# A change to a kernel

A Trainium2 kernel in raw Bass. Each change is traced through the code before it is run; then its result is given, and at the end why.

## The inputs

From the reference program:

~~~python
kernel_name = 'mk_prb_d1_jaxref_r8_77c25b'
~~~

The reference program's inputs, by name, type and shape:

~~~text
L0_attn_source: float32 [32, 256, 128]
L0_attn_Wq: float32 [16, 128, 64]
L0_attn_bq: float32 [16, 64]
L0_attn_Wk: float32 [16, 128, 64]
L0_attn_bk: float32 [16, 64]
L0_attn_Wv: float32 [16, 128, 64]
L0_attn_bv: float32 [16, 64]
L0_attn_Wc: float32 [1024, 128]
L0_attn_bc: float32 [128]
L0_ffn_gate_w: float32 [8, 128]
L0_ffn_gate_b: float32 [8]
L0_ffn_w1: float32 [8, 256, 128]
L0_ffn_b1: float32 [8, 256]
L0_ffn_w3: float32 [8, 256, 128]
L0_ffn_b3: float32 [8, 256]
L0_ffn_w2: float32 [8, 128, 128]
L0_ffn_b2: float32 [8, 128]
L0_ffn_sw1: float32 [256, 128]
L0_ffn_sb1: float32 [256]
L0_ffn_sw3: float32 [256, 128]
L0_ffn_sb3: float32 [256]
L0_ffn_sw2: float32 [128, 128]
L0_ffn_sb2: float32 [128]
~~~

## The kernel

This version passes the check below. Parts that the changes do not touch are left out, as marked.

~~~python
from contextlib import ExitStack
import numpy as np
import concourse.bass as bass
from concourse import mybir
ALU = mybir.AluOpType
ACT = mybir.ActivationFunctionType
AX = mybir.AxisListType
F32 = mybir.dt.float32
F32R = mybir.dt.float32r
I32 = mybir.dt.int32
U32 = mybir.dt.uint32
P = 128
H, DK = 16, 64
PAIRS = H // 2
STEPS = PAIRS
E = 8
NE = E + 1
# ... lines 18 to 25 left out
R_PER_SEQ = STEPS - 2
def is_int(v):
    return isinstance(v, int)
def units_before(b):
    if is_int(b) and b <= FIRST_R:
        return 2 * b
    if is_int(b) and b > END_R:
        return 2 * FIRST_R + STEPS * (END_R - FIRST_R) + 2 * (b - END_R)
    return STEPS * b - (STEPS - 2) * FIRST_R
# ... lines 35 to 52 left out
class Unit:
    def __init__(self, b, s, end):
        if s < 0:
            b, s = b - 1, s + STEPS
        routing = not is_int(b) or FIRST_R <= b < END_R
        there = not is_int(b) or 0 <= b < end
        self.shared = there and s < 2
        self.routed = there and s >= 2 and routing
        self.there = self.shared or self.routed
        self.tt, self.j, self.b = s, s - 2, b
        self.q = s % 2
        if self.there:
            self.n = units_before(b) + s
        if self.routed:
            self.r = R_PER_SEQ * (b - FIRST_R) + self.j
def build(nc, source, Wq, bq, Wk, bk, Wv, bv, Wc, bc, gate_w, gate_b, w1, b1, w3, b3, w2, b2,
          sw1, sb1, sw3, sb3, sw2, sb2, out):
    B, L, D = source.shape
    assert D == P and L == 2 * P
    KT = L // P
    TILES = B * KT
# ... lines 74 to 78 left out
    SCALE = float(DK) ** -0.5
    QCOLS = [L - P * kt for kt in range(KT)]
    QOFF = [sum(QCOLS[:kt]) for kt in range(KT)]
    SW = sum(QCOLS)
    HALF_SEQS = B // HALVES
# ... lines 84 to 87 left out
    STATS_PARTS = [slice(0, 2 * GROUP * STATS_FIRST), slice(2 * GROUP * STATS_FIRST, TILES)]
# ... lines 89 to 92 left out
    xnT_dram = nc.dram_tensor("xnT_dram", (B, P, 2 * L), F32).ap()
    xn_dram = nc.dram_tensor("xn_dram", (TOKENS + P, P), F32).ap()
    sum_dram = nc.dram_tensor("sum_dram", (TOKENS + P, P), F32).ap()
    bias_dram = nc.dram_tensor("bias_dram", (NE, 2, 2 * P), F32).ap()
    slots_dram = [nc.dram_tensor(f"slots_dram{h}", (P * RT, 2), I32).ap() for h in range(HALVES)]
    ctx = ExitStack()
    with ctx:
        def sb(name, shape, dt=F32):
            return ctx.enter_context(nc.sbuf_tensor(name, shape, dt))
# ... lines 102 to 105 left out
        ident = sb("ident", [P, P])
        mask = sb("mask", [P, L])
        ones2 = sb("ones2", [P, P], F32R)
        before_f = sb("before_f", [P, P])
        before = sb("before", [P, P], F32R)
        ones = sb("ones", [P, P], F32R)
        zeros = sb("zeros", [P, P])
        wqkv = [sb(f"wqkv{part}", [P, 3, H * DK], F32R) for part in range(2)]
        w13 = [sb(f"w13{part}", [P, NE * 4 * P], F32R) for part in range(2)]
        w2T = sb("w2T", [P, NE * P])
        wc = sb("wc", [P, PAIRS, P])
        gateT = [sb(f"gateT{part}", [P, E], F32R) for part in range(2)]
        b13 = sb("b13", [P, NE * 4 * P])
        b2r = sb("b2r", [P, NE * P], F32R)
        bv_bb = sb("bv_bb", [P, H * DK])
        bqk = sb("bqk", [P, 2, PAIRS])
        gate_bb = sb("gate_bb", [P, E])
# ... lines 123 to 130 stand in the diff
        moments = sb("moments", [P, TILES, 2])
        rstd = sb("rstd", [P, TILES])
        xg = sb("xg", [P, 2, GROUP, P])
        xnT = [sb(f"xnT{part}", [P, 2, GROUP * P], F32R) for part in range(2)]
        logits = sb("logits", [P, TILES, E])
        first_key = sb("first_key", [P, E])
        restart = sb("restart", [P, E, HT])
        tile_no = sb("tile_no", [P, RT])
        token_no = sb("token_no", [P, TILES], I32)
        score = sb("score", [P, HT, E])
# ... lines 141 to 149 left out
        per_e_i = sb("per_e_i", [P, E], I32)
        end_cmp = raw[:, 3, 0:RT * E].rearrange("p (j e) -> p j e", e=E)
        slot_i = [sb(f"slot_i{k}", [P, HT], I32) for k in range(3)]
        slot_f = [sb(f"slot_f{k}", [P, HT]) for k in range(2)]
        pairs = sb("pairs", [P, HALVES, 2, HT, 2], I32)
        slot_row = sb("slot_row", [P, HALVES, 2, HT], U32)
        tile_e = sb("tile_e", [P, RT])
        tile_expert = sb("tile_expert", [P, HALVES * RT], I32)
        slots = sb("slots", [P, HALVES * RT, 2], I32)
        xT = [sb(f"xT{par}", [P, 2, L], F32R) for par in range(2)]
# ... lines 160 to 171 stand in the diff
        xuT = [sb(f"xuT{part}", [P, 2, P], F32R) for part in range(2)]
        hb = sb("hb", [P, 4 * P])
        hgl = sb("hgl", [P, 2, 2 * P])
        gmin = sb("gmin", [P, 2, P])
        lclip = sb("lclip", [P, 2, P])
        th = sb("th", [P, 2, P])
        tg = sb("tg", [P, 2, P])
# ... lines 179 to 184 stand in the diff
        zeroed = sem("zeroed")
        zeroed_dve = sem("zeroed_dve")
        consts = sem("consts")
        bias_raw_in = sem("bias_raw_in")
        bias_hi = sem("bias_hi")
        bias_lo = sem("bias_lo")
        bias_in = sem("bias_in")
        bias_ordered = sem("bias_ordered")
        bias_in_dram = sem("bias_in_dram")
        b13_in = [sem(f"b13_in_{name}") for name in ("shared", "routed")]
# ... lines 195 to 236 left out
        rdenom_done = sem("rdenom_done")
        v_proj = sem("v_proj")
        v_biased = sem("v_biased")
        v_scaled = sem("v_scaled")
        av_done = sem("av_done")
        heads_ready = sem("heads_ready")
# ... lines 243 to 247 left out
        xuT_done = sem("xuT_done")
        xuT_hi = sem("xuT_hi")
        xuT_lo = sem("xuT_lo")
# ... lines 251 to 257 left out
        a_ready = sem("a_ready")
        aT_done = sem("aT_done")
        aT_ready = sem("aT_ready")
# ... lines 261 to 266 left out
        def unit(b, s):
            return Unit(b, s, B)
        def group_at(b, s, late):
            if not is_int(b):
                return None
            k = STEPS * b + s - late
            g = k // 2 + 1
            return g if k >= 0 and k % 2 == 0 and g < GROUPS else None
        def half_at(b, s, late):
            if not is_int(b):
                return None
            for h in range(HALVES):
                if STEPS * b + s == 2 * (GROUPS // HALVES * (h + 1) - 2) + 3 + late:
# ... lines 280 to 285 left out
        def stats_at(b, s):
            k = STEPS * b + s if is_int(b) else 0
            return STATS_FIRST + k // 2 if k % 2 and k // 2 < GROUPS // 2 - STATS_FIRST else None
        w13_steps = (3, 4, 6, 11, 12, 14, 19, 20)
        def w13_at(b, s):
            return w13_steps.index(STEPS * b + s) if is_int(b) and STEPS * b + s in w13_steps else None
# ... lines 292 to 294 left out
        def normalise(eng, g):
            eng.wait_ge(rstd_done, 2 if g < 2 * STATS_FIRST else 4)
            eng.wait_ge(xg_in[g % 2], 16 * (g // 2 + 1))
            for t in range(GROUP):
                n = g * GROUP + t
                ins = eng.tensor_scalar(xg[:, g % 2, t, :], xg[:, g % 2, t, :], moments[:, n, 0:1], rstd[:, n:n + 1],
                                        ALU.subtract, ALU.mult)
            ins.then_inc(xn_done[g > 0], 1)
        block = ctx.enter_context(nc.Block())
        def main_loop(eng, sequence):
            for i in range(B // 2):
# ... lines 306 to 308 left out
        def _(sp):
# ... lines 310 to 312 left out
            raw13, raw2 = bias13_raw, bias2[0]
            for w, (routed, shared) in enumerate(((b1, sb1), (b3, sb3))):
                sp.dma_start(raw13[w * NE:w * NE + E, :], routed).then_inc(bias_raw_in, 16)
                sp.dma_start(raw13[w * NE + E:w * NE + NE, :], shared.rearrange("(a f) -> a f", a=1)).then_inc(bias_raw_in, 16)
            sp.dma_start(raw2[0:E, :], b2).then_inc(bias_raw_in, 16)
            sp.dma_start(raw2[E:NE, :], sb2.rearrange("(a f) -> a f", a=1)).then_inc(bias_raw_in, 16)
            for i, w in enumerate((Wq, Wk, Wv)):
                sp.dma_start(raw[:, i, :].rearrange("p (h k) -> p h k", h=H), w.rearrange("h d k -> d h k")).then_inc(raw_qkv_in, 16)
            def load_w13(e):
                for w, (routed, shared) in enumerate(((w1, sw1), (w3, sw3))):
                    src = routed[e] if e < E else shared
# ... lines 324 to 330 left out
            sp.dma_start(gate_bb[:, :], gate_b.rearrange("(a e) -> a e", a=1).to_broadcast([P, E])).then_inc(small_in, 16)
            for k, bias in enumerate((bc, sb2)):
                sp.dma_start(out_bias[:, k, :], bias.rearrange("(a e) -> a e", a=1).to_broadcast([P, P])).then_inc(small_in, 16)
            sp.dma_start(bv_bb[:, :], bv.rearrange("h k -> (h k)").rearrange("(a n) -> a n", a=1).to_broadcast([P, H * DK])).then_inc(small_in, 16)
            load_x(1)
            sp.wait_ge(bias_ordered, 1)
            for w in range(2):
                sp.dma_start(bias_dram[:, w, :], bias13[w * NE:(w + 1) * NE, :]).then_inc(bias_in_dram, 16)
            def spread_bias(e0, e1):
                src = bias_dram[e0:e1].rearrange("e w f -> (e w f)").rearrange("(a n) -> a n", a=1)
                sp.dma_start(b13[:, e0 * 4 * P:e1 * 4 * P], src.to_broadcast([P, (e1 - e0) * 4 * P])).then_inc(b13_in[e0 == 0], 16)
# ... lines 342 to 344 left out
            for part, row in enumerate((0, 32)):
                sp.dma_start(b2r[row:row + 1, :].bitcast(F32).rearrange("p (e d) -> p e d", e=NE), bias2[1 + part][:, :].bitcast(F32)).then_inc(bias_in, 16)
            sp.wait_ge(bias_in_dram, 32)
            spread_bias(E, NE)
# ... lines 349 to 354 left out
            def store_xnT(g):
                sp.wait_ge(xnT_lo, g + 1)
                for part in range(2):
                    n = GROUP // KT
                    dst = xnT_dram[g * n:(g + 1) * n].rearrange("s p (a l) -> p s a l", a=2)[:, :, part]
                    sp.dma_start(dst, xnT[part][:, g % 2].bitcast(F32).rearrange("p (s l) -> p s l", l=L)).then_inc(xnT_stored[g % 2], 16)
# ... lines 361 to 363 left out
            def copy_out(lo, hi):
                def rows(t):
                    return t[lo:hi].rearrange("(a r) d -> a (r d)", a=P)
                sp.dma_start(rows(out_rows), rows(sum_dram)).then_inc(out_stored, 16)
# ... lines 368 to 381 left out
            for b in range(FIRST_R):
                for s in range(STEPS):
# ... lines 384 to 393 left out
                    if STEPS * b + s in range(6, 10):
                        init_sum(STEPS * b + s - 6)
                    if STEPS * b + s == 16:
# ... lines 397 to 404 left out
                sp.wait_ge(v_proj, PAIRS // 2 * (b + 1))
                g = (b + 2) // (GROUP // KT)
                sp.wait_ge(xnT_stored[g % 2], 32 * (g // 2 + 1))
                load_seq(b + 2, b % 2)
            def reload(i0, i1):
                with sp.Fori(i0, i1) as i:
                    for par in range(2):
                        sp.wait_ge(v_proj, PAIRS // 2 * (2 * i + par + 1))
# ... lines 413 to 422 left out
            reload(done_in // 2 + 1, B // 2 - 1)
            sp.wait_ge(added, 16 * (add_index_of_seq(END_R - 1) + 1))
            copy_out(TOKENS // HALVES, END_R * L)
            sp.wait_ge(added, 16 * (add_index_of_seq(B - 1) + 1))
            copy_out(END_R * L, TOKENS)
            sp.wait_ge(out_stored, 48)
        @block.gpsimd
        def _(pool):
            pool.memset(b2r[:, :].bitcast(F32), 0.0).then_inc(zeroed, 1)
            pool.memset(ident[:, :], 0.0).then_inc(zeroed, 1)
# ... lines 433 to 435 left out
            pool.affine_select(out=ident[:, :], in_=ident[:, :], compare_op=ALU.not_equal, fill=1.0, base=0,
# ... lines 437 to 462 left out
            def gather(u):
# ... lines 464 to 470 left out
                if not is_int(u.r) or u.r >= 2:
                    pool.wait_ge(xuT_done, u.r - 1)
# ... lines 473 to 475 left out
                pool.indirect_dma_start(out=xu[:, u.j % 2, :], out_offset=None, in_=xn_dram[:, :],
# ... lines 477 to 483 left out
            def add_tile(u):
# ... lines 485 to 487 left out
                pool.indirect_dma_start(out=sum_dram[:, :], out_offset=bass.IndirectOffsetOnAxis(ap=slot[:, u.j, 0:1].bitcast(U32), axis=0),
                                        in_=yu[:, u.q, :], in_offset=None, compute_op=ALU.add).then_inc(added, 16)
            def add_seq(b, par):
                pool.wait_ge(y_ready, b + 1)
                apart(pool)
                before_add(add_index_of_seq(b))
                pool.dma_start(sum_dram[bass.ds(b * L, L)].rearrange("(t p) d -> p t d", p=P), yout[par][:, :, :],
                               accum_op=ALU.add).then_inc(added, 16)
            def sequence(i, par):
                b = 2 * i + par
                for s in range(STEPS):
# ... lines 499 to 506 stand in the diff
                        add_tile(u)
                    if s == 3 and not (is_int(b) and b == 0):
                        add_seq(b - 1, 1 - par)
                    for part in range(2 * SCATTER_STEPS):
                        h = half_at(b, s, SCATTERS_LATE + part)
                        if h is not None:
                            scatter_slots(h, part, STEPS * (FIRST_R - b) - s + part)
            main_loop(pool, sequence)
            add_seq(B - 1, 1)
        @block.scalar
        def _(act):
# ... lines 518 to 521 left out
            def split_w13(e, bank):
                act.wait_ge(wT_done, 1 if e == E else e + 2)
                for w in range(2):
                    ins = act.activation(w13[0][:, (4 * e + 2 * w) * P:(4 * e + 2 * w + 2) * P].rearrange("p (two j) -> p two j", two=2),
                                         bank[:, 2 * P * w:2 * P * (w + 1)].rearrange("p (j two) -> p two j", two=2), ACT.Copy)
                ins.then_inc(wT_hi, 1)
            def halve_w2(e, n, bank, k):
                act.wait_ge(w2T_done, k)
                act.activation(w2T[:, e * P:(e + n) * P], bank[:, 0:n * P], ACT.Copy, scale=0.5).then_inc(w2T_ready, 1)
            def take_root(part):
                act.wait_ge(moments_done, part + 1)
                cols = STATS_PARTS[part]
                act.activation(rstd[:, cols], rstd[:, cols], ACT.Sqrt).then_inc(std_done, 1)
# ... lines 535 to 538 left out
            for i in range(3):
                act.activation(wqkv[0][:, i, :], raw[:, i, :], ACT.Copy).then_inc(qkv_hi, 1)
            split_w13(E, p_s[0])
            halve_w2(E, 1, p_h, 1)
            act.activation(gateT[0][:, :], p_h[:, P:P + E], ACT.Copy).then_inc(gate_hi, 1)
            def split_xnT(g):
                act.wait_ge(xnT_done, g + 1)
                if g >= 2:
                    act.wait_ge(xnT_stored[g % 2], 32 * (g // 2))
                act.activation(xnT[0][:, g % 2, :], p_t[:, :], ACT.Copy).then_inc(xnT_hi, 1)
            def copy_logits(g):
                act.wait_ge(gate_done, g + 1)
                act.activation(logits[:, g * GROUP:(g + 1) * GROUP, :].rearrange("p t e -> p (t e)"), p_t[:, 0:GROUP * E],
                               ACT.Copy).then_inc(logits_ready, 1)
            def qk_evac(b, p):
                act.wait_ge(qk_proj, PAIRS * b + p + 1)
                for j in range(2):
# ... lines 556 to 569 stand in the diff
                if not (is_int(b) and b == 0 and p < 2):
                    act.wait_ge(wc_done, PAIRS * b + p - 1)
# ... lines 572 to 578 stand in the diff
            def evac_aT(u):
                act.wait_ge(aT_done, u.n + 1)
                act.activation(aT[:, u.q, :], p_t[:, P:2 * P], ACT.Copy).then_inc(aT_ready, 1)
            def weigh(u):
                act.wait_ge(yu_done, u.r + 1)
                if not is_int(u.r) or u.r >= 2:
                    b, j = (u.b, u.j - 2) if u.j >= 2 else (u.b - 1, u.j + R_PER_SEQ - 2)
                    act.wait_ge(added, 16 * (add_index_of_tile(b, j) + 1))
                act.activation(yu[:, u.q, :], p_t[:, 2 * P:3 * P], ACT.Copy, scale=weight_of_slot[:, u.j, :]).then_inc(yu_ready, 1)
            def sequence(i, par):
                b = 2 * i + par
                for s in range(STEPS):
                    if s + 1 < PAIRS:
# ... lines 592 to 605 stand in the diff
                        halve_w2(4 * w2_at(b, s), 4, p_h, w2_at(b, s) + 2)
                    exps(b, s, 1)
                    if unit(b, s).there:
                        tanh(unit(b, s))
                    if unit(b, s - 2).routed:
                        weigh(unit(b, s - 2))
                    g = group_at(b, s, 1)
                    if g is not None:
                        split_xnT(g)
                    g = group_at(b, s, 2)
# ... lines 616 to 623 left out
                    if h is not None:
                        act.wait_ge(gate_sub, h + 1)
                        act.activation(score[:, :, :], score[:, :, :], ACT.Exp).then_inc(gate_exp, 1)
            split_xnT(0)
            act.wait_ge(xnT_hi, 1)
            for par in range(2):
                act.activation(xT[par][:, 0, :], xnT[0][:, 0, par * L:(par + 1) * L].bitcast(F32), ACT.Copy).then_inc(first_xT, 1)
# ... lines 631 to 634 left out
            heads_evac(B - 1, PAIRS - 2)
            heads_evac(B - 1, PAIRS - 1)
        @block.tensor
        def _(pe):
# ... lines 639 to 642 left out
            def turn_w13(e, bank):
# ... lines 644 to 646 left out
                for w in range(2):
                    for u in range(2):
                        ins = pe.transpose(bank[:, (2 * w + u) * P:(2 * w + u + 1) * P], w13_raw(e)[:, w, u, :], ident[:, :])
                ins.then_inc(wT_done, 1)
            def turn_w2(k):
                pe.wait_ge(raw_w2_in, 16)
                for e in range(4):
                    ins = pe.transpose(p_h[:, e * P:(e + 1) * P], w2_raw[:, 4 * k + e, :], ident[:, :])
# ... lines 655 to 658 left out
            pe.transpose(p_h[:, 0:P], sw2_raw, ident[:, :])
            pe.transpose(p_h[:, P:P + E], gate_raw, ident[0:E, 0:E]).then_inc(w2T_done, 1)
            def wait_turned(b, s):
                if STEPS * b + s >= 1:
                    pe.wait_ge(aT_ready, units_before(b) + min(s, 2))
            def turn_xn(g, b, s):
# ... lines 665 to 668 left out
                for t in range(GROUP):
                    ins = pe.transpose(p_t[:, t * P:(t + 1) * P], xg[:, g % 2, t, :], ident[:, :])
                ins.then_inc(xnT_done, 1)
            def gate(g, b, s):
                pe.wait_ge(xnT_lo, g + 1)
                wait_turned(b, s)
                for t in range(GROUP):
                    cols = slice(t * P, (t + 1) * P)
                    ins = three(p_t[:, t * E:(t + 1) * E], [xnT[k][:, g % 2, cols] for k in range(2)],
                                [gateT[k][:, :] for k in range(2)], start=True, stop=True, skip_group_check=True)
                ins.then_inc(gate_done, 1)
            def count_tokens(h, b):
                pe.wait_ge(h_biased, units_before(b + 1))
                pe.wait_ge(wT_lo, NE)
                pe.wait_ge(rt, RT_STEPS * h + RT_CHOSEN)
                m = chosen[:, :, :].rearrange("p t e -> p (t e)")
                pe.matmul(p_h[:, 0:HT * E], before[:, :], m, start=True, stop=True, skip_group_check=True)
# ... lines 686 to 693 stand in the diff
                if u.tt == 0 and is_int(u.b) and 0 < u.b <= 3:
                    pe.wait_ge(wT_lo, sum(k < STEPS * u.b for k in w13_steps) + 1)
                for h in range(HALVES):
                    if u.tt == 0 and is_int(u.b) and h in [half_at(u.b - 1, s, 6) for s in range(2, STEPS)]:
                        pe.wait_ge(rt, RT_STEPS * h + RT_COUNTED)
                if u.shared:
                    stat = [xT[par][:, k, u.tt * P:(u.tt + 1) * P] for k in range(2)]
                    w = [w[:, E * 4 * P:] for w in w13]
                else:
                    pe.wait_ge(xuT_lo, u.r + 1)
                    stat = [xuT[k][:, u.q, :] for k in range(2)]
# ... lines 705 to 712 stand in the diff
                g = group_at(b, s, 3)
                if g is not None:
# ... lines 715 to 726 stand in the diff
                else:
                    at = bass.ds(expert[u.j] * P, P)
                    dst = p_t[:, 2 * P:3 * P]
                    pe.matmul(dst, aT[:, u.q, :], w2T[:, at], start=True, stop=False, skip_group_check=True)
                    pe.matmul(dst, ones2[:, :], b2r[:, at], start=False, stop=True, skip_group_check=True).then_inc(yu_done, 1)
            def project_qk(b, p, par):
                if p == 0:
                    if is_int(b) and b < 2:
                        pe.wait_ge(first_xT, 4)
                    else:
                        pe.wait_ge(xT_in[par], 16 * ((b - par) // 2) if is_int(b) else 8 * (b - par))
                if not (is_int(b) and b == 0 and p == 0):
                    pe.wait_ge(qk_ready, PAIRS * b + p)
                for j in range(2):
                    ins = three(p_qk[:, j * L:(j + 1) * L], [w[:, j, p * P:(p + 1) * P] for w in wqkv],
                                [xT[par][:, k, :] for k in range(2)], start=True, stop=True)
                ins.then_inc(qk_proj, 1)
            def scores(b, p):
                pe.wait_ge(qk_ready, PAIRS * b + p + 1)
                if not (is_int(b) and b == 0 and p == 0):
                    pe.wait_ge(masked, 2 * (PAIRS * b + p))
                for kt in range(KT):
                    for hh in range(2):
                        rows = slice(DK * hh, DK * (hh + 1))
                        ins = pe.matmul(p_s[hh][:, QOFF[kt]:QOFF[kt] + QCOLS[kt]],
                                        qk[rows, p % 2, 1, kt * P:(kt + 1) * P], qk[rows, p % 2, 0, kt * P:L],
                                        start=True, stop=True, skip_group_check=True)
                        if kt == KT - 1:
                            ins.then_inc(scores_done, 1)
            def project_v(b, g, par):
                if not (is_int(b) and b == 0 and g == 0):
                    pe.wait_ge(v_biased, PAIRS // 2 * b + g)
                cols = slice(g * 2 * P, (g + 1) * 2 * P)
                for kt in range(KT):
                    dst = p_v[:, kt * 2 * P:(kt + 1) * 2 * P]
# ... lines 762 to 778 stand in the diff
                pe.wait_ge(heads_ready, PAIRS * b + p + 1)
                if p == 0 and not (is_int(b) and b == 0):
                    pe.wait_ge(y_ready, b)
                for tt in range(KT):
                    ins = pe.matmul(p_acc[:, tt * P:(tt + 1) * P], headsT[:, p % 2, tt * P:(tt + 1) * P], wc[:, p, :],
                                    start=(p == 0 and tt == 0), stop=False, skip_group_check=True)
                ins.then_inc(wc_done, 1)
            def pair_before(b, s, late):
                if s >= late:
                    return b, s - late
                return None if is_int(b) and b == 0 else (b - 1, s - late + PAIRS)
# ... lines 790 to 792 left out
            def sequence(i, par):
                b = 2 * i + par
                r0 = R_PER_SEQ * (b - FIRST_R)
                for s in range(STEPS):
                    scores(b, s)
                    h = half_at(b, s, 6)
                    if h is not None:
                        count_tokens(h, b)
                    u, out_u, nxt = unit(b, s), unit(b, s - 2), unit(b, s + 1)
                    if s + 1 == STEPS or not nxt.routed:
                        nxt = None
                    if u.routed:
                        if is_int(u.r) and u.r % RT == 0:
                            pe.wait_ge(rt, RT_STEPS * (u.r // RT + 1))
# ... lines 807 to 812 stand in the diff
                        pe.wait_ge(h_biased, units_before(b + 1))
                        turn_w2(w2_at(b, s))
                    if w13_at(b, s) is not None:
                        pe.wait_ge(w2T_ready, min(b, 1) + 2)
                        turn_w13(w13_at(b, s), p_h)
                    if s + 2 < PAIRS:
# ... lines 819 to 828 stand in the diff
                        project_v(b + 1, 0, 1 - par)
                    if pair_before(b, s, 2):
# ... lines 831 to 838 stand in the diff
                    g = group_at(b, s, 2)
                    if g is not None:
                        gate(g, b, s)
            turn_xn(0, 0, 0)
            pe.wait_ge(weights_ready, 2)
            project_qk(0, 0, 0)
            project_v(0, 0, 0)
            project_qk(0, 1, 0)
            pe.wait_ge(weights_ready, 3)
            gate(0, 0, 0)
# ... lines 849 to 856 stand in the diff
            dve.memset(zeros[:, :], 0.0).then_inc(zeroed_dve, 1)
            dve.memset(ones2[:, :].bitcast(F32), 0.0).then_inc(zeroed_dve, 1)
            dve.wait_ge(zeroed_dve, 2)
            for row in (0, 32):
                dve.memset(ones2[row:row + 1, :].bitcast(F32), 1.0)
            dve.memset(ones[:, :].bitcast(F32), 1.0)
            for e in range(E):
                dve.memset(first_key[:, e:e + 1], float(E - e))
            dve.memset(restart[:, :, 1:], 1.0)
            dve.memset(restart[:, :, 0:1], 0.0).then_inc(weights_ready, 1)
            dve.wait_ge(bias_raw_in, 16 * 6)
            dve.tensor_copy(bias13[:, :].rearrange("p (two j) -> p two j", two=2),
                            bias13_raw[:, :].rearrange("p (j two) -> p two j", two=2)).then_inc(bias_ordered, 1)
            dve.tensor_copy(bias2[1][:, :], bias2[0][:, :]).then_inc(bias_hi, 1)
            dve.wait_ge(bias_hi, 1)
            dve.tensor_tensor(bias2[2][:, :], bias2[0][:, :], bias2[1][:, :].bitcast(F32), ALU.subtract).then_inc(bias_lo, 1)
            dve.wait_ge(consts, 3)
            dve.tensor_copy(before[:, :], before_f[:, :])
# ... lines 875 to 883 left out
            def add_eps(part):
                dve.wait_ge(rstd_done, 2 * part + 1)
                cols = STATS_PARTS[part]
                dve.tensor_scalar(rstd[:, cols], moments[:, cols, 1], EPS, None, ALU.add).then_inc(moments_done, 1)
            def invert_std(part):
                dve.wait_ge(std_done, part + 1)
                cols = STATS_PARTS[part]
                dve.reciprocal(rstd[:, cols], rstd[:, cols]).then_inc(rstd_done, 1)
                dve.wait_ge(rstd_done, 2 * part + 2)
            def split_w13(e, bank):
                dve.wait_ge(wT_hi, 1 if e == E else e + 2)
                for w in range(2):
                    def halves(t):
                        return t[:, (4 * e + 2 * w) * P:(4 * e + 2 * w + 2) * P].rearrange("p (two j) -> p two j", two=2)
                    ins = dve.tensor_tensor(halves(w13[1]), bank[:, 2 * P * w:2 * P * (w + 1)].rearrange("p (j two) -> p two j", two=2),
                                            halves(w13[0]).bitcast(F32), ALU.subtract)
# ... lines 900 to 906 left out
            for i in range(3):
                dve.wait_ge(qkv_hi, i + 1)
                ins = dve.tensor_tensor(wqkv[1][:, i, :], raw[:, i, :], wqkv[0][:, i, :].bitcast(F32), ALU.subtract)
            ins.then_inc(weights_ready, 1)
            def split_xnT(g):
# ... lines 912 to 914 left out
                dve.tensor_tensor(xnT[1][:, g % 2, :], p_t[:, :], xnT[0][:, g % 2, :].bitcast(F32), ALU.subtract).then_inc(xnT_lo, 1)
# ... lines 916 to 920 left out
            def over_experts(t):
                return t[:, :].unsqueeze(2).to_broadcast([P, HT, E])
            def subtract_max(h):
# ... lines 924 to 926 left out
                dve.tensor_tensor(score[:, :, :], lg, over_experts(red[0]), ALU.subtract).then_inc(gate_sub, 1)
            def gate_softmax(h):
# ... lines 929 to 931 left out
                then(dve.reciprocal(red[1][:, :], red[0][:, :]))
                then(dve.tensor_tensor(score[:, :, :], score[:, :, :], over_experts(red[1]), ALU.mult))
                then(dve.tensor_tensor(ranked[:, :, :], score[:, :, :], gate_bb[:, :].unsqueeze(1).to_broadcast([P, HT, E]), ALU.add))
            def choose(h, c):
                keys = first_key[:, :].unsqueeze(1).to_broadcast([P, HT, E])
                then(dve.tensor_reduce(red[0][:, :], ranked[:, :, :], AX.X, ALU.max))
                then(dve.tensor_tensor(scratch[:, :, :], ranked[:, :, :], over_experts(red[0]), ALU.is_equal))
                then(dve.tensor_tensor(scratch[:, :, :], scratch[:, :, :], keys, ALU.mult))
                then(dve.tensor_reduce(red[0][:, :], scratch[:, :, :], AX.X, ALU.max))
                then(dve.tensor_tensor(hit[c][:, :, :], keys, over_experts(red[0]), ALU.is_equal))
                if c == 0:
                    then(dve.scalar_tensor_tensor(out=ranked[:, :, :], in0=hit[0][:, :, :], scalar=MASKED, in1=ranked[:, :, :],
                                                  op0=ALU.mult, op1=ALU.add))
                then(dve.tensor_tensor(scratch[:, :, :], hit[c][:, :, :], score[:, :, :], ALU.mult))
# ... lines 946 to 954 left out
            def place(h):
                dve.wait_ge(counted, h + 1)
                then(dve.tensor_copy(count[:, :, :], p_h[:, HT * E:2 * HT * E].rearrange("p (t e) -> p e t", e=E)))
                then(dve.tensor_tensor_scan(upto[:, :, :].rearrange("p e t -> p (e t)"), restart[:, :, :].rearrange("p e t -> p (e t)"),
                                            count[:, :, :].rearrange("p e t -> p (e t)"), 0.0, ALU.mult, ALU.add))
# ... lines 960 to 963 left out
                then(dve.tensor_tensor_scan(per_e[2][:, :], per_e[1][:, :], per_e[0][:, :], 0.0, ALU.mult, ALU.add))
                then(dve.tensor_tensor(per_e[3][:, :], per_e[2][:, :], per_e[0][:, :], ALU.subtract))
                then(dve.tensor_scalar(per_e[3][:, :], per_e[3][:, :], float(P), None, ALU.mult))
                then(dve.tensor_tensor(upto[:, :, :], upto[:, :, :], count[:, :, :], ALU.subtract))
                then(dve.tensor_tensor(upto[:, :, :], upto[:, :, :], per_e[3][:, :].unsqueeze(2).to_broadcast([P, E, HT]), ALU.add))
# ... lines 969 to 971 left out
            def place_choice(h, c):
                then(dve.tensor_tensor(scratch[:, :, :], hit[c][:, :, :], ranked[:, :, :], ALU.mult))
# ... lines 974 to 977 left out
                then(dve.scalar_tensor_tensor(out=slot_row[:, h, c, :], in0=slot_i[1][:, :], scalar=float(RT), in1=slot_i[2][:, :],
                                              op0=ALU.mult, op1=ALU.add))
            def place_first(h):
                place_choice(h, 0)
            def place_second(h):
                place_choice(h, 1)
                then(dve.tensor_tensor(end_cmp[:, :, :], tile_no[:, :].unsqueeze(2).to_broadcast([P, RT, E]),
                                       per_e[2][:, :].unsqueeze(1).to_broadcast([P, RT, E]), ALU.is_ge))
# ... lines 986 to 989 left out
            def mask_and_max(b, p):
                for hh in range(2):
                    if hh == 0 and not (is_int(b) and b == 0 and p < 2):
                        dve.wait_ge(probs_ready, 2 * (PAIRS * b + p - 1))
                        apart(dve)
                    dve.wait_ge(scores_done, 2 * (PAIRS * b + p) + hh + 1)
                    apart(dve)
                    for kt in range(KT):
                        cols = slice(QOFF[kt], QOFF[kt] + QCOLS[kt])
                        ins = dve.tensor_tensor_reduce(out=masked_s[:, p % 2, hh, cols], in0=p_s[hh][:, cols],
                                                       in1=mask[:, 0:QCOLS[kt]], scale=-SCALE, scalar=-MASKED,
                                                       op0=ALU.add, op1=ALU.min, accum_out=neg_max[:, p % 2, hh, kt:kt + 1])
                    ins.then_inc(masked, 1)
            def bias_values(b, g):
                if not (is_int(b) and b == 0 and g == 0):
                    dve.wait_ge(v_scaled, PAIRS * b + 2 * g)
                dve.wait_ge(v_proj, PAIRS // 2 * b + g + 1)
                dve.tensor_tensor(vb[:, :, :], p_v[:, :].rearrange("p (t n) -> p t n", t=KT),
# ... lines 1008 to 1025 stand in the diff
                    dve.wait_ge(hgl_done, u.n)
                dve.wait_ge(h_done, u.n + 1)
                dve.tensor_tensor(hb[:, :], p_h[:, :], b13[:, at], ALU.add).then_inc(h_biased, 1)
                dve.wait_ge(h_biased, u.n + 1)
                dve.tensor_tensor(hgl[:, u.q, :], hb[:, 2 * P:4 * P], hb[:, 0:2 * P], ALU.mult).then_inc(hgl_done, 1)
            def unit_clip(u):
                dve.wait_ge(hgl_done, u.n + 1)
                dve.tensor_scalar(gmin[:, u.q, :], hgl[:, u.q, 0:P], LIMIT, None, ALU.min).then_inc(g_ready, 1)
                dve.tensor_scalar(lclip[:, u.q, :], hgl[:, u.q, P:2 * P], LIMIT, -LIMIT, ALU.min, ALU.max).then_inc(l_ready, 1)
            def unit_gate(u):
                dve.wait_ge(tanh_done, u.n + 1)
                dve.scalar_tensor_tensor(out=tg[:, u.q, :], in0=th[:, u.q, :], scalar=1.0, in1=gmin[:, u.q, :],
                                         op0=ALU.add, op1=ALU.mult).then_inc(tg_done, 1)
            def unit_linear(u):
# ... lines 1040 to 1042 left out
                dve.scalar_tensor_tensor(out=act_a[:, u.q, :], in0=lclip[:, u.q, :], scalar=1.0, in1=tg[:, u.q, :],
                                         op0=ALU.add, op1=ALU.mult).then_inc(a_ready, 1)
            def finish(b, par):
                dve.wait_ge(wc_done, PAIRS * (b + 1))
                if not (is_int(b) and b < 2):
                    dve.wait_ge(added, 16 * (add_index_of_seq(b - 2) + 1))
                dve.tensor_tensor(yout[par][:, :, :], p_acc[:, 0:L].rearrange("p (t d) -> p t d", t=KT),
                                  out_bias[:, 2, :].unsqueeze(1).to_broadcast([P, KT, P]), ALU.add).then_inc(y_ready, 1)
            def sequence(i, par):
                b = 2 * i + par
                for s in range(STEPS):
# ... lines 1054 to 1059 stand in the diff
                    if g is not None:
                        ins = statistics(g)
                        if g == GROUPS // 2 - 1:
                            ins.then_inc(rstd_done, 1)
                            add_eps(1)
                    if stats_at(b, s - 1) == GROUPS // 2 - 1:
                        invert_std(1)
                    u = unit(b, s)
                    expert = None
                    if u.routed:
                        if is_int(u.r) and u.r % RT == 0:
                            dve.wait_ge(rt, RT_STEPS * (u.r // RT + 1))
                        if is_int(u.r) and u.r == 0:
                            dve.wait_ge(b13_in[1], 16)
                        expert = dve.value_load(tile_expert[0:1, bass.ds(u.r, 1)], min_val=0, max_val=E - 1)
                    for late, stage in enumerate(routing_stages):
                        h = half_at(b, s, late)
                        if h is not None and stage:
                            stage(h)
                    if w13_at(b, s) is not None:
                        split_w13(w13_at(b, s), p_h)
                    if u.there:
# ... lines 1082 to 1094 stand in the diff
                        split_xnT(g)
            split_xnT(0)
            dve.wait_ge(xnT_lo, 1)
            for par in range(2):
                dve.tensor_copy(xT[par][:, 1, :], xnT[1][:, 0, par * L:(par + 1) * L].bitcast(F32)).then_inc(first_xT, 1)
            split_w13(E, p_s[0])
            dve.wait_ge(gate_hi, 1)
            dve.tensor_tensor(gateT[1][:, :], p_h[:, P:P + E], gateT[0][:, :].bitcast(F32), ALU.subtract).then_inc(weights_ready, 1)
            dve.wait_ge(small_in, 16 * SMALL)
# ... lines 1104 to 1109 stand in the diff
def kernel(**inputs):
    import numpy as np
    import concourse.bacc as bacc
    from concourse.bass_utils import run_bass_kernel_spmd
    nc = bacc.Bacc("TRN2", target_bir_lowering=False, num_devices=1)
    names = [f"L0_attn_{n}" for n in _INS[0]] + [f"L0_ffn_{n}" for n in _INS[1]]
    arrays = {f"in_{n}": np.ascontiguousarray(inputs[n]) for n in names}
    args = [nc.dram_tensor(n, a.shape, F32, kind="ExternalInput").ap() for n, a in arrays.items()]
    out = nc.dram_tensor("out_0", arrays["in_L0_attn_source"].shape, F32, kind="ExternalOutput").ap()
    build(nc, *args, out)
    return run_bass_kernel_spmd(nc, [arrays], core_ids=[0]).results[0]["out_0"]
~~~

## The check

Each version is built for the chip and then run in the instruction-level simulator with its race detector on. The run must end, and the outputs must be finite and agree with the reference within bounds. A version can fail by a data race, a semaphore race, a deadlock, NaN or inf, wrong values, a read of memory that it has not written, or a refusal by the build. The simulator fills memory that was never written with NaN and refuses most reads of bytes that still belong to an earlier tile.

## Change 1, to the kernel above

~~~diff
--- before.py
+++ after.py
@@ -123,8 +123,6 @@
         out_bias = sb("out_bias", [P, 3, P])
         raw = sb("raw", [P, 4, 1024])
         raw_first = sb("raw_first", [P, 2, P])
-        bias13_raw = sb("bias13_raw", [2 * NE, 2 * P])
-        bias13 = sb("bias13", [2 * NE, 2 * P])
         bias2 = [sb(f"bias2_{k}", [NE, P], F32R if k else F32) for k in range(3)]
         xs = sb("xs", [P, XS, 2 * GROUP, P])
         stats = sb("stats", [P, XS, 2 * GROUP, 6])
@@ -160,12 +158,12 @@
         yout = [sb(f"yout{par}", [P, KT, P]) for par in range(2)]
         qk = sb("qk", [P, 2, 2, L])
         masked_s = sb("masked_s", [P, 2, 2, SW])
-        probs = sb("probs", [P, 2, 2, SW])
+        probs = sb("probs", [P, 3, 2, SW])
         neg_max = sb("neg_max", [P, 2, 2, KT])
-        denom = sb("denom", [P, 2, KT, 2])
-        rdenom = sb("rdenom", [P, 2, KT, 2])
+        denom = sb("denom", [P, 3, KT, 2])
+        rdenom = sb("rdenom", [P, 3, KT, 2])
         vb = sb("vb", [P, KT, 2 * P])
-        vs = sb("vs", [P, 2, KT, P])
+        vs = sb("vs", [P, 3, KT, P])
         headsT = sb("headsT", [P, 2, L])
         slot = sb("slot", [P, R_PER_SEQ, 2], I32)
         xu = sb("xu", [P, 2, P])
@@ -179,6 +177,8 @@
         act_a = sb("act_a", [P, 2, P])
         aT = sb("aT", [P, 2, P])
         yu = sb("yu", [P, 2, P])
+        bias13_raw = xu[0:2 * NE].rearrange("p a d -> p (a d)")
+        bias13 = yu[0:2 * NE].rearrange("p a d -> p (a d)")
         p_qk, p_v, p_s0, p_s1, p_o, p_acc, p_h, p_t = [ps(n) for n in
             ("p_qk", "p_v", "p_s0", "p_s1", "p_o", "p_acc", "p_h", "p_t")]
         p_s = [p_s0, p_s1]
@@ -499,8 +499,8 @@
                     g = group_at(b, s, 0)
                     if g is not None:
                         normalise(pool, g)
-                    nxt = unit(b, s + 2)
-                    if s + 2 < STEPS and nxt.routed:
+                    nxt = unit(b, s + 3) if s + 3 < STEPS else unit(b + 1, s + 3 - STEPS)
+                    if nxt.routed:
                         gather(nxt)
                     u = unit(b, s - 3)
                     if u.routed:
@@ -556,14 +556,15 @@
                     ins = act.activation(qk[:, p % 2, j, :], p_qk[:, j * L:(j + 1) * L], ACT.Identity, bias=bqk[:, j, p:p + 1])
                 ins.then_inc(qk_ready, 1)
             def exps(b, p, hh):
-                if hh == 0 and not (is_int(b) and b == 0 and p < 2):
-                    act.wait_ge(av_done, PAIRS * b + p - 1)
+                n3 = (PAIRS * b + p) % 3
+                if hh == 0 and not (is_int(b) and b == 0 and p < 3):
+                    act.wait_ge(av_done, PAIRS * b + p - 2)
                 act.wait_ge(masked, 2 * (PAIRS * b + p) + hh + 1)
                 for kt in range(KT):
                     cols = slice(QOFF[kt], QOFF[kt] + QCOLS[kt])
-                    ins = act.activation(probs[:, p % 2, hh, cols], masked_s[:, p % 2, hh, cols], ACT.Exp,
+                    ins = act.activation(probs[:, n3, hh, cols], masked_s[:, p % 2, hh, cols], ACT.Exp,
                                          bias=neg_max[:, p % 2, hh, kt:kt + 1], scale=-1.0,
-                                         accum_out=denom[:, p % 2, kt, hh:hh + 1])
+                                         accum_out=denom[:, n3, kt, hh:hh + 1])
                 ins.then_inc(probs_ready, 1)
             def heads_evac(b, p):
                 act.wait_ge(av_done, PAIRS * b + p + 1)
@@ -572,7 +573,7 @@
                 act.activation(headsT[:, p % 2, :], p_o[:, 0:L], ACT.Copy).then_inc(heads_ready, 1)
             def split_xu(u):
                 act.wait_ge(xuT_done, u.r + 1)
-                act.activation(xuT[0][:, u.q, :], p_o[:, L:L + P], ACT.Copy).then_inc(xuT_hi, 1)
+                act.activation(xuT[0][:, u.q, :], p_t[:, 3 * P:4 * P], ACT.Copy).then_inc(xuT_hi, 1)
             def tanh(u):
                 act.wait_ge(g_ready, u.n + 1)
                 act.activation(th[:, u.q, :], gmin[:, u.q, :], ACT.Tanh, scale=ALPHA / 2).then_inc(tanh_done, 1)
@@ -592,14 +593,14 @@
                         qk_evac(b, s + 1)
                     elif not (is_int(b) and b == B - 1):
                         qk_evac(b + 1, 0)
-                    if not (is_int(b) and b == 0 and s < 2):
-                        heads_evac(*((b, s - 2) if s >= 2 else (b - 1, s - 2 + PAIRS)))
                     exps(b, s, 0)
                     if unit(b, s - 1).there:
                         evac_aT(unit(b, s - 1))
                     u = unit(b, s + 1)
                     if s + 1 < STEPS and u.routed:
                         split_xu(u)
+                    if not (is_int(b) and b == 0 and s < 2):
+                        heads_evac(*((b, s - 2) if s >= 2 else (b - 1, s - 2 + PAIRS)))
                     if w13_at(b, s) is not None:
                         split_w13(w13_at(b, s), p_h)
                     if w2_at(b, s) is not None:
@@ -686,8 +687,7 @@
                 pe.matmul(p_h[:, HT * E:2 * HT * E], ones[:, :], m, start=True, stop=True, skip_group_check=True).then_inc(counted, 1)
             def turn_xu(u, b, s):
                 pe.wait_ge(xu_in[u.j % 2], 16 * ((u.r - u.j % 2) // 2 + 1) if is_int(u.r) else 8 * (u.r - u.j % 2) + 16)
-                pe.wait_ge(heads_ready, PAIRS * b + s - 1)
-                pe.transpose(p_o[:, L:L + P], xu[:, u.j % 2, :], ident[:, :]).then_inc(xuT_done, 1)
+                pe.transpose(p_t[:, 3 * P:4 * P], xu[:, u.j % 2, :], ident[:, :]).then_inc(xuT_done, 1)
             def unit_in(u, par):
                 if not (is_int(u.n) and u.n == 0):
                     pe.wait_ge(h_biased, u.n)
@@ -705,8 +705,7 @@
                     at = bass.ds(expert[u.j] * (4 * P), 4 * P)
                     w = [w[:, at] for w in w13]
                 three(p_h[:, :], stat, w, start=True, stop=True).then_inc(h_done, 1)
-            def unit_turn(u, b, s):
-                pe.wait_ge(a_ready, u.n + 1)
+            def wait_read(b, s):
                 g = group_at(b, s, 2)
                 if g is not None:
                     pe.wait_ge(xnT_lo, g + 1)
@@ -715,12 +714,18 @@
                     pe.wait_ge(logits_ready, g + 1)
                 if unit(b, s - 3).routed:
                     pe.wait_ge(yu_ready, unit(b, s - 3).r + 1)
+                if unit(b, s).routed:
+                    pe.wait_ge(xuT_lo, unit(b, s).r + 1)
+            def unit_turn(u):
+                pe.wait_ge(a_ready, u.n + 1)
                 pe.transpose(p_t[:, P:2 * P], act_a[:, u.q, :], ident[:, :]).then_inc(aT_done, 1)
             def unit_out(u, b, s):
                 pe.wait_ge(aT_ready, u.n + 1)
-                nxt = unit(b, s - 1)
+                nxt, turned = unit(b, s - 1), unit(b, s + 1)
                 if nxt.there:
                     pe.wait_ge(aT_ready, nxt.n + 1)
+                if s + 1 < STEPS and turned.routed:
+                    pe.wait_ge(xuT_lo, turned.r + 1)
                 if u.shared:
                     pe.matmul(p_acc[:, u.tt * P:(u.tt + 1) * P], aT[:, u.q, :], w2T[:, E * P:], start=False, stop=False,
                               skip_group_check=True)
@@ -762,17 +767,15 @@
                     ins = three(dst, [xT[par][:, k, kt * P:(kt + 1) * P] for k in range(2)],
                                 [w[:, 2, cols] for w in wqkv], start=True, stop=True)
                 ins.then_inc(v_proj, 1)
-            def values(b, p, turned):
+            def values(b, p):
                 pe.wait_ge(v_scaled, PAIRS * b + p + 1)
-                if turned and turned.routed:
-                    pe.wait_ge(xuT_lo, turned.r + 1)
                 if not (is_int(b) and b == 0 and p == 0):
                     pe.wait_ge(heads_ready, PAIRS * b + p)
                 for kt in range(KT):
                     for hh in range(2):
                         rows = slice(DK * hh, DK * (hh + 1))
-                        ins = pe.matmul(p_o[rows, kt * P:L], vs[:, p % 2, kt, rows],
-                                        probs[:, p % 2, hh, QOFF[kt]:QOFF[kt] + QCOLS[kt]],
+                        ins = pe.matmul(p_o[rows, kt * P:L], vs[:, (PAIRS * b + p) % 3, kt, rows],
+                                        probs[:, (PAIRS * b + p) % 3, hh, QOFF[kt]:QOFF[kt] + QCOLS[kt]],
                                         start=(kt == 0), stop=(kt == KT - 1), skip_group_check=True)
                 ins.then_inc(av_done, 1)
             def out_projection(b, p):
@@ -807,6 +810,13 @@
                         load_expert(u.r, u.j)
                     if out_u.routed and s < 2:
                         load_expert(out_u.r, out_u.j)
+                    if pair_before(b, s, 2):
+                        values(*pair_before(b, s, 2))
+                    wait_read(b, s)
+                    if nxt:
+                        turn_xu(nxt, b, s)
+                    if unit(b, s - 1).there:
+                        unit_turn(unit(b, s - 1))
                     if u.there:
                         unit_in(u, par)
                     if w2_at(b, s) is not None:
@@ -819,10 +829,6 @@
                         project_qk(b, s + 2, par)
                     elif not (is_int(b) and b == B - 1):
                         project_qk(b + 1, s + 2 - PAIRS, 1 - par)
-                    if nxt:
-                        turn_xu(nxt, b, s)
-                    if unit(b, s - 1).there:
-                        unit_turn(unit(b, s - 1), b, s)
                     if s % 2 and s + 1 < STEPS:
                         project_v(b, (s + 1) // 2, par)
                     elif s % 2 and not (is_int(b) and b == B - 1):
@@ -831,8 +837,6 @@
                         out_projection(*pair_before(b, s, 2))
                     if out_u.there:
                         unit_out(out_u, b, s)
-                    if pair_before(b, s, 1):
-                        values(*pair_before(b, s, 1), nxt)
                     g = group_at(b, s, 1)
                     if g is not None:
                         turn_xn(g, b, s)
@@ -849,8 +853,9 @@
             pe.wait_ge(bias_in, 16 * 2)
             pe.wait_ge(small_in, 16 * SMALL)
             main_loop(pe, sequence)
+            values(B - 1, PAIRS - 2)
             out_projection(B - 1, PAIRS - 2)
-            values(B - 1, PAIRS - 1, None)
+            values(B - 1, PAIRS - 1)
             out_projection(B - 1, PAIRS - 1)
         @block.vector
         def _(dve):
@@ -1008,18 +1013,20 @@
                                   bv_bb[:, g * 2 * P:(g + 1) * 2 * P].unsqueeze(1).to_broadcast([P, KT, 2 * P]), ALU.add).then_inc(v_biased, 1)
             def invert_denom(b, p):
                 dve.wait_ge(probs_ready, 2 * (PAIRS * b + p) + 2)
-                dve.reciprocal(rdenom[:, p % 2], denom[:, p % 2]).then_inc(rdenom_done, 1)
+                n3 = (PAIRS * b + p) % 3
+                dve.reciprocal(rdenom[:, n3], denom[:, n3]).then_inc(rdenom_done, 1)
             def scale_values(b, p):
                 dve.wait_ge(rdenom_done, PAIRS * b + p + 1)
                 dve.wait_ge(v_biased, PAIRS // 2 * b + p // 2 + 1)
-                if not (is_int(b) and b == 0 and p < 2):
-                    dve.wait_ge(av_done, PAIRS * b + p - 1)
-                dve.tensor_tensor(vs[:, p % 2].rearrange("p t (h k) -> p t h k", h=2),
+                n3 = (PAIRS * b + p) % 3
+                if not (is_int(b) and b == 0 and p < 3):
+                    dve.wait_ge(av_done, PAIRS * b + p - 2)
+                dve.tensor_tensor(vs[:, n3].rearrange("p t (h k) -> p t h k", h=2),
                                   vb[:, :, :].rearrange("p t (h k) -> p t h k", h=4)[:, :, 2 * (p % 2):2 * (p % 2) + 2, :],
-                                  rdenom[:, p % 2].unsqueeze(3).to_broadcast([P, KT, 2, DK]), ALU.mult).then_inc(v_scaled, 1)
+                                  rdenom[:, n3].unsqueeze(3).to_broadcast([P, KT, 2, DK]), ALU.mult).then_inc(v_scaled, 1)
             def split_xu(u):
                 dve.wait_ge(xuT_hi, u.r + 1)
-                dve.tensor_tensor(xuT[1][:, u.q, :], p_o[:, L:L + P], xuT[0][:, u.q, :].bitcast(F32), ALU.subtract).then_inc(xuT_lo, 1)
+                dve.tensor_tensor(xuT[1][:, u.q, :], p_t[:, 3 * P:4 * P], xuT[0][:, u.q, :].bitcast(F32), ALU.subtract).then_inc(xuT_lo, 1)
             def unit_product(u, expert):
                 at = slice(E * 4 * P, NE * 4 * P) if u.shared else bass.ds(expert * (4 * P), 4 * P)
                 if not (is_int(u.n) and u.n == 0):
@@ -1054,6 +1061,10 @@
                     mask_and_max(b, s)
                     if s == 2 and not (is_int(b) and b == 0):
                         finish(b - 1, 1 - par)
+                    if s or b:
+                        before = (b, s - 1) if s else (b - 1, PAIRS - 1)
+                        invert_denom(*before)
+                        scale_values(*before)
                     if s % 2 == 0:
                         bias_values(b, s // 2)
                     g = stats_at(b, s)
@@ -1082,13 +1093,9 @@
                         unit_product(u, expert)
                     if s + 1 < STEPS and unit(b, s + 1).routed:
                         split_xu(unit(b, s + 1))
-                    invert_denom(b, s)
                     if u.there:
                         unit_clip(u)
-                    scale_values(b, s)
-                    if u.there:
                         unit_gate(u)
-                    if u.there:
                         unit_linear(u)
                     g = group_at(b, s, 1)
                     if g is not None:
@@ -1104,6 +1111,8 @@
             dve.tensor_tensor(out_bias[:, 2, :], out_bias[:, 0, :], out_bias[:, 1, :], ALU.add)
             dve.wait_ge(b13_in[0], 16)
             main_loop(dve, sequence)
+            invert_denom(B - 1, PAIRS - 1)
+            scale_values(B - 1, PAIRS - 1)
             finish(B - 1, 1)
 _INS = ["source", "Wq", "bq", "Wk", "bk", "Wv", "bv", "Wc", "bc"], ["gate_w", "gate_b", "w1", "b1", "w3", "b3", "w2", "b2",
         "sw1", "sb1", "sw3", "sb3", "sw2", "sb2"]
~~~

### Trace

1. Hunks in order.
   - `bias13_raw` and `bias13` become views of `xu[0:18]` and `yu[0:18]`.
   - `probs`, `denom`, `rdenom` and `vs` go from two slots to three, indexed `(PAIRS*b+p) % 3`.
   - Pool gathers unit s+3, also across a sequence edge.
   - ACT: `exps` waits one value less; `split_xu` reads `p_t[:, 3P:4P]`; `heads_evac` moves after `split_xu`.
   - PE: `turn_xu` targets `p_t` and drops its `heads_ready` wait; `wait_read` is split out; `values(s-2)`, `turn_xu` and `unit_turn` move before `unit_in`; `unit_out` gains an `xuT_lo` wait; the tail gains one `values`.
   - DVE: `invert_denom` and `scale_values` move to the next step; a tail pair is added.

2. Aliased bias tiles. Both `xu` and `yu` are F32 [128,2,128], so `xu[0:18]` flattens to [18,256], the old shape. Does a gather overwrite `bias13_raw` early? Its only reader is the DVE copy that raises `bias_ordered`. The slot lists a gather needs come from routing work later on the DVE queue. For `yu`, `weigh` waits `yu_done`, which goes back through `a_ready` to a DVE unit issued after `b13_in[0]`. That load waits `bias_in_dram` 32, after both stores of `bias13`. Both overlaps are ordered.

3. Space. Added: `probs` 2·384·4 = 3072, `vs` 1024, and 16 twice. Removed: 2048. Net is +2080 bytes per partition. Allocations are partly left out, so no total can be formed.

4. Three slots, n = 8b+s. `exps(n)` waits `av_done` n−2, so values 0..n−3 are complete; n−3 is the last user of slot n%3. n=3 waits 1 and n=10 waits 8. `scale_values(n)` has the same bound for `vs`. `denom` slot n%3 was last read by `invert_denom(n-3)`, which precedes `scale(n-3)` and so `values(n-3)`. `masked_s` and `neg_max` stay at two slots, with `probs_ready` 2(n−1) covering `exps(n-2)`.

5. `vb` with delayed scaling. At DVE step 2, `scale_values(1)` precedes `bias_values(b,1)`, which waits `v_scaled` 8b+2: met. At step 0 of b=1, scaling of (0,7) gives `v_scaled` 8 before the wait for 8. At an odd step, scaling of s−1 uses the group biased one step before. The local name `before` hides the tensor only inside `sequence`; the tensor's copy is outside it.

6. `p_o`. PE step s runs `values(s-2)` after `heads_ready` 8b+s−2, which is `heads_evac(s-3)` from ACT step s−1. `out_projection(s-2)` later waits `heads_ready` from ACT step s. Before that evacuation ACT needs scores(s), `aT_done` of s−1 and `xuT_done` of s+1, all issued earlier in PE step s. No cycle.

7. `p_t` is one bank, and the Trainium skill's PSUM page states that two engines on one bank and quadrant collide even at disjoint columns. Can ACT read columns 3P:4P after `turn_xu` while `unit_turn` writes P:2P? ACT runs `evac_aT(unit s-1)` first, and that waits `aT_done` of the later transpose. Where unit s−1 is absent, PE issues no such transpose. The read is held off.

8. Can `turn_xu(s+1)` write while `evac_aT(s-2)` still reads? For s=2 at the first routed sequence, the preceding `unit_out` is absent and its `aT_ready` wait with it. But `wait_read` waits `xuT_lo` of unit 2, raised after ACT `split_xu`, which follows `evac_aT(unit 0)`. For s=1 in the steady part, PE step 0 ran `unit_out` of the previous unit 6, waiting `aT_ready` of unit 7. For s=3..6 the s=2 argument repeats. In shared-only sequences `unit_turn(1)` waits `a_ready`, which needs tanh(1), after `evac_aT(0)` on ACT.

9. Other `p_t` readers. `weigh(s-3)` is closed by `yu_ready` in `wait_read`. DVE `split_xu(s+1)` is closed against `unit_out` by `xuT_lo`. Where unit s−2 is routed, ACT's next `p_t` read is `weigh(s-2)`, gated by `yu_done`, itself after that `xuT_lo`. Group reads are closed by `xnT_lo` and `logits_ready`; `turn_xn` follows `unit_out`, with part of its waits left out. The yu matmul pair is contiguous, so no other start flag falls inside its sum; of the other users of the bank, the transposes do not accumulate.

10. Operand slots. `xuT[q]` for unit s+1 is rewritten after `xuT_done`; PE matmuls complete in order, so `unit_in(s-1)` is finished. `aT[q]` for s−1 is rewritten after `aT_done`, issued after `unit_out(s-3)`. Both hold.

11. Gather, three ahead. Steps 0..4 fetch units 3..7; step 7 fetches unit 2 of b+1; steps 5 and 6 meet shared units. The slot is reused after `xuT_done` r−1, meaning r−2 was turned, at PE step s for pool step s. PE step s uses gathers from pool step s−2, so no cycle. The two `xu_in` semaphores still hold one transfer each. At b=B−1, unit(B,2) has `there` false.

12. Is `slot[:, j]` rewritten before its scatter-add ends? j=0 is added at step 5, the next add is at step 6, and the gather is at step 7. j=5 is added at step 2, `add_seq` is at 3, and the gather is at 4. The intervening add calls `before_add`, whose body is left out; its name and the accumulate rule suggest it waits for the previous add. The first gather also moves one step before FIRST_R; whether its lists are scattered by then lies in left-out constants.

13. PE-DVE progress. `values(s-2)` waits a scaling done at DVE step s−1, which needs ACT step s−2's exponentials. `unit_turn(s-1)` needs ACT tanh at step s−1, behind `heads_evac(s-3)`, whose `values` ran at PE step s−1. `project_v` at odd s needs a bias from DVE step s−1. The chain moves forward.

14. Tail. PE runs values 6, projection 6, values 7, projection 7; ACT evacuates 6 then 7; DVE scales 7 and then finishes. `v_scaled` reaches 8B and each count matches.

15. Every printed hazard closes. The riskiest new access is `turn_xu` writing `p_t` beside `evac_aT`, closed by `pe.wait_ge(xuT_lo, unit(b, s).r + 1)`. Residual doubt lies in the earlier first gather and in space. The forecast is a pass.

Verdict before the run: it passes the check (chance of passing: 80 in 100).

### Result

The version passed the check. It also gave the right result on a Trainium2 chip.

## Why change 1 passed

A near version failed with a data race:

~~~text
PsumBankConflict: PSUM bank conflict (core 0): Activation READ(p_t) and the earlier PE WRITE(p_t) both use PSUM bank 7, partitions 0-31, and nothing orders them: the earlier instruction is PE instruction #1313 and engine Activation is only synchronized with PE instructions through #1312.
Prior Instruction I-10132 :  PE Matmult wait:S[xu_in0]>=16 out=[dt.float32@p_t_set+384:[[512, 128], [1, 128]]] in=[dt.float32@ident_set:[[128, 128], [1, 128]], dt.float32@xu_set:[[256, 128], [1, 128]]] start_tensor_calc=True stop_tensor_calc=True is_transpose=True tile_size=(128, 128) tile_position=(0, 0)  update:S[xuT_done]++1
[cut]
~~~

From that version to this one:

~~~diff
--- before.py
+++ after.py
@@ -706,6 +706,5 @@
                     w = [w[:, at] for w in w13]
                 three(p_h[:, :], stat, w, start=True, stop=True).then_inc(h_done, 1)
-            def unit_turn(u, b, s):
-                pe.wait_ge(a_ready, u.n + 1)
+            def wait_read(b, s):
                 g = group_at(b, s, 2)
                 if g is not None:
@@ -716,6 +715,8 @@
                 if unit(b, s - 3).routed:
                     pe.wait_ge(yu_ready, unit(b, s - 3).r + 1)
-                if u.routed:
-                    pe.wait_ge(xuT_lo, u.r + 1)
+                if unit(b, s).routed:
+                    pe.wait_ge(xuT_lo, unit(b, s).r + 1)
+            def unit_turn(u):
+                pe.wait_ge(a_ready, u.n + 1)
                 pe.transpose(p_t[:, P:2 * P], act_a[:, u.q, :], ident[:, :]).then_inc(aT_done, 1)
             def unit_out(u, b, s):
@@ -812,8 +813,9 @@
                     if pair_before(b, s, 2):
                         values(*pair_before(b, s, 2))
-                    if unit(b, s - 1).there:
-                        unit_turn(unit(b, s - 1), b, s)
+                    wait_read(b, s)
                     if nxt:
                         turn_xu(nxt, b, s)
+                    if unit(b, s - 1).there:
+                        unit_turn(unit(b, s - 1))
                     if u.there:
                         unit_in(u, par)
~~~

The tightest place is bank `p_t`, which now also takes the `xu` transpose at columns 3P:4P. The deciding rule, in the Trainium skill's PSUM page and in the message, is that PE and ACT may not touch one bank and partitions unordered; the page adds that this holds even at disjoint columns.

The passing order is `wait_read`, `turn_xu(nxt)`, then `unit_turn(unit(b, s - 1))`. ACT's `evac_aT` waits `aT_done`, raised by the last of these. PE completes in order, so both writes are over when ACT reads.

The near version issued `unit_turn` first. Its `aT_done` released `evac_aT` while the following `turn_xu` could still write. The message shows that write: `p_t_set+384` from `xu_set`, waiting `xu_in0` at 16, `xuT_done` raised, PE #1313. ACT is ordered only through #1312, likely the `unit_turn` transpose. The read is likely `evac_aT` of unit 0 at s=1, where the first routed tile is turned.

`pe.wait_ge(xuT_lo, unit(b, s).r + 1)` does the other half. Where unit s is routed, it holds both transposes until the split of unit s, and thus `evac_aT` of unit s−2 before it on ACT, has read; at s=1 unit s is shared and the wait is absent. The near version named unit s−1 there; whether that alone would fail was not run.

The trace in hindsight. The forecast was right. Steps 7 and 8 decided it, but only partly. Step 7 uses the new order to protect `split_xu` from `unit_turn`, and step 8 handles `evac_aT` of unit s−2. Neither names the near failure: `evac_aT` of unit s−1 beside `turn_xu`. Step 15 says that the `xuT_lo` wait closes `turn_xu` beside `evac_aT`; that is true only for unit s−2 where unit s is routed, and for unit s−1 it is the issue order that closes it.

Step 11 is false at the sequence edge: "at PE step s for pool step s" holds for pool steps 1 to 4. Pool step 7 depends on the turn at PE step 5, and step 0 on the previous sequence's PE step 6; both are earlier, so its conclusion stands.

Step 9's "do not accumulate" covers only the transposes and leaves out the gate's `three`, whose body is unprinted; step 12 rested on `before_add` and the scatter timing, step 3 on a partial space sum. The pass settles that the build fits and that no race was reported.

To carry over. When a PE write is moved into a PSUM bank that another engine reads on the same partitions, check for each reader of the bank that the write is issued no later than some PE instruction that the reader waits for, directly or through a chain of waits (an earlier wait on the reader's own engine counts, as in step 7), or that the write waits in such a way for that reader, whatever the columns.
